# A change to a kernel

A Trainium2 kernel in raw Bass. Each change is traced through the code before it is run; then its result is given, and at the end why.

## The inputs

From the reference program:

~~~python
kernel_name = 'mk_gnn_resnorm_d4_gnn_r8_f2c5f4'
~~~

The reference program's inputs, by name, type and shape:

~~~text
x: float32 [12500, 64]
src: int32 [200000]
dst: int32 [200000]
edge_attr_64: float32 [200000, 64]
edge_type_8: int32 [200000]
edge_weight: float32 [200000]
L0_gnn_W_self: float32 [64, 64]
L0_gnn_W_neigh: float32 [64, 64]
L0_gnn_bias: float32 [64]
L1_gnn_W1: float32 [64, 64]
L1_gnn_b1: float32 [64]
L1_gnn_W2: float32 [64, 64]
L1_gnn_b2: float32 [64]
L2_gnn_W: float32 [64, 128]
L2_gnn_b: float32 [64]
L2_gnn_gamma: float32 [64]
L2_gnn_beta: float32 [64]
L3_gnn_W_self: float32 [64, 64]
L3_gnn_b_self: float32 [64]
L3_gnn_W: float32 [8, 64, 64]
L3_gnn_att_src: float32 [8, 64]
L3_gnn_att_dst: float32 [8, 64]
L3_gnn_bias: float32 [8, 64]
~~~

## The kernel

This version passes the check below. Parts that the changes do not touch are left out, as marked.

~~~python
import concourse.bass as bass
from concourse import mybir
from contextlib import ExitStack
N, E, D, R = 12500, 200000, 64, 8
P, S = 125, 8
GE = P * S
G = E // GE
Q = 4
IT = G // Q
W = 128
NW = -(-N // W)
NP = NW * W
FW = 32
BT = 7
NB = NW // BT
BC = BT * W
HB = BC // 2
TAIL = N - (NB - 1) * BC
TAIL_TILES, TAIL_ROWS = TAIL // W, TAIL % W
HROW = 72
T = E // P
SG = 100
# ... lines 23 to 28 left out
def program(nc, x, src_p, dst_p, type_p, weight_p, dst_f, type_f, edge_attr, weights, out):
    f32, i32, i16, bf16 = mybir.dt.float32, mybir.dt.int32, mybir.dt.int16, mybir.dt.bfloat16
    ALU, ACT, AX = mybir.AluOpType, mybir.ActivationFunctionType, mybir.AxisListType
    dram = lambda n, s, d=f32: nc.dram_tensor(n, s, d, kind="Internal").ap()
# ... lines 33 to 38 left out
    alpha_d = dram("alpha_d", (E,))
    run_out_d, run_in_d = dram("run_out_d", (2, P, 2 * R + 2)), dram("run_in_d", (2, P, 2 * R))
    with ExitStack() as ctx:
        sb = lambda n, s, d=f32: ctx.enter_context(nc.sbuf_tensor(n, s, d))
        ps = lambda n, s: ctx.enter_context(nc.psum_tensor(n, s, f32))
        sem = lambda n: ctx.enter_context(nc.semaphore(n))
        ident, iota = sb("ident", [128, 128]), sb("iota", [128, W])
        fine_col, node_col = sb("fine_col", [128, NP // FW]), sb("node_col", [128, NW])
        rel_col = sb("rel_col", [128, R])
        wt = {n: sb("w_" + n, list(s)) for n, s in WEIGHTS}
        wn66, wj66 = sb("wn66", [D + 2, D + 2]), sb("wj66", [D + 2, D])
        wd65, wself65 = sb("wd65", [65, D]), sb("wself65", [65, D])
        sdw, brow = sb("sdw", [D, 2 * R]), sb("brow", [1, D])
        eps_col = sb("eps_col", [128, 1])
        idx = sb("idx", [P, Q, S], i32)
        gat = sb("gat", [P, Q, S, HROW])
# ... lines 55 to 69 stand in the diff
        wint = sb("wint", [1, 3, G], i32)
        xs, xd = sb("xs", [128, 2, BT, D]), sb("xd", [128, 2, BT, D + 1])
        stage, xt = sb("stage", [128, 2, BC]), sb("xt", [65, 2, BC])
        ya, yb, yo = sb("ya", [128, BT, D]), sb("yb", [128, BT, D]), sb("yo", [128, 2, BT, D])
        r1, r2 = sb("r1", [128, BT]), sb("r2", [128, BT])
        sd, self_w = sb("sd", [128, BT, 2 * R]), sb("self_w", [128, BT, R])
        bn, bnm = sb("bn", [D, 25, 6]), sb("bnm", [D, 6])
        trip_flat = trip[0:P, :, :, :].rearrange("p g s c -> p (g s c)")
        scan_flat = trip_s[0:P, :, :].rearrange("p t c -> p (t c)")
        dtab3 = trip_s[:, :, :].rearrange("p t c -> p (t c)").bitcast(bf16)[:, 0:NW * 6 * R]\
            .rearrange("p (w c k r) -> p w c k r", w=NW, c=2, k=3)
        src_i, type_i, dst_i = [trip_flat.bitcast(i32)[:, k * T:(k + 1) * T] for k in range(3)]
        dstn_i = scan_flat.bitcast(i32)[:, 0:T]
# ... lines 83 to 90 stand in the diff
        scan_dst_i, scan_type_i = fwd.bitcast(i32), rtype.bitcast(i32)
        run_row = gat[0:1, :, :, :].rearrange("a q s c -> a (q s c)")[:, 0:P * (2 * R + 2)]\
            .rearrange("a (p c) -> a p c", p=P)
        carry_row = ea[0:1, :, :, :].rearrange("a q s d -> a (q s d)")[:, 0:P * 2 * R].rearrange("a (p c) -> a p c", p=P)
        init_row = oh[0:1, :, :, :].rearrange("a u s w -> a (u s w)")[:, 0:P * 2 * R].rearrange("a (p c) -> a p c", p=P)
        score, gap, self_score, self_gap = trip_s[0:P, :, 0], trip_s[0:P, :, 1], trip_s[0:P, :, 2], off
        oht_tile = oht[:, :].rearrange("n (p s) -> n p s", s=S)
        p_sum, p_tr = ps("p_sum", [128, 2, 512]), ps("p_tr", [128, 2, 512])
        p_a, p_b = ps("p_a", [128, 2, 512]), ps("p_b", [128, 2, 512])
        p_tr_flat = p_tr[:, :, :].rearrange("p a c -> p (a c)")
        s_load = [sem(f"s_load{k}") for k in range(6)]
# ... lines 102 to 106 left out
        s_gat = [sem(f"s_gat{q}") for q in range(Q)]
        s_free = [sem(f"s_free{q}") for q in range(Q)]
        s_ea = [sem(f"s_ea{q}") for q in range(Q)]
        s_hest = [sem(f"s_hest{q}") for q in range(Q)]
        s_held = [sem(f"s_held{q}") for q in range(Q)]
        s_pre, s_msg = sem("s_pre"), sem("s_msg")
        s_oh = [[sem(f"s_oh{n}_{h}") for h in range(2)] for n in range(5)]
        s_agg = [sem(f"s_agg{n}") for n in range(5)]
        s_sum = [sem(f"s_sum{n}") for n in range(5)]
        s_acc, s_scan_copy = sem("s_acc"), sem("s_scan_copy")
# ... lines 117 to 120 left out
        s_ein, s_eout, s_alpha, s_alphad, s_alphal = [sem(n) for n in
                                                      ("s_ein", "s_eout", "s_alpha", "s_alphad", "s_alphal")]
        NS = 6
        s_tail = sem("s_tail")
        s_xs = [sem(f"s_xs{u}") for u in range(2)]
        s_xfree = [sem(f"s_xfree{n}") for n in range(NS)]
        s_tr = {n: sem(f"s_tr{n}") for n in (0, 1, 2, 4, 5)}
        s_stage = {n: sem(f"s_stage{n}") for n in (0, 1, 2, 4, 5)}
        s_mid = {n: sem(f"s_mid{n}") for n in (1, 2, 3, 5)}
# ... lines 130 to 132 left out
        s_y = {n: sem(f"s_y{n}") for n in (0, 1, 3, 4, 5)}
        s_yst = [sem(f"s_yst{u}") for u in range(2)]
        s_yfree = {n: sem(f"s_yfree{n}") for n in (0, 1, 3, 4, 5)}
        s_table = sem("s_table")
# ... lines 137 to 142 stand in the diff
        block = ctx.enter_context(nc.Block())
        class Chain:
            def __init__(self, eng, s):
                self.eng, self.s, self.n = eng, s, 0
            def start(self):
                self.eng.sem_clear(self.s)
                self.n = 0
            def add(self, ins):
                ins.then_inc(self.s, 1)
                self.n += 1
# ... lines 153 to 157 left out
        def wait_reg(eng, s, v):
            eng.wait_ge(s, v)
            eng.sem_inc(s_turn, 1)
        def group_windows(eng, table, g):
            v = eng.value_load(win[0:1, table, bass.ds(g, 1)], min_val=0, max_val=(NW * G << 16) - 1)
            return eng.snap((v >> 7) & 511), eng.snap((v & 127) + 1), eng.snap(v >> 16)
        def within(v, most):
            return nc.s_assert_within(v, 0, most, skip_runtime_bounds_check_because=(
                "a group's last window holds its largest dst, which is below N"))
        def two_step(eng, first, second):
            def snap(v):
                return v if isinstance(v, int) else eng.snap(v)
            first(0, 0, 0)
            with eng.Fori(0, NI - 1) as it:
                first(it, 1, snap(it * 2 + 1))
                second(it, 0, snap(it * 2))
                first(snap(it + 1), 0, snap(it * 2 + 2))
                second(it, 1, snap(it * 2 + 1))
            first(NI - 1, 1, NB - 1)
            for u in range(2):
                second(NI - 1, u, NB - 2 + u)
        def rows(table, b):
# ... lines 180 to 185 stand in the diff
        Y = {0: x1_d, 1: x2_d, 3: x3_d, 5: out}
        NI = NB // 2
        stored = {0: 0, 1: 1, 3: 2, 4: 3, 5: 4}
        @block.sync
        def _(sp):
# ... lines 191 to 197 stand in the diff
            sp.dma_start(type_i, type_p.rearrange(flat)).then_inc(s_load[4], 16)
            sp.dma_start(dstn_i, dst_f.rearrange("(p t) -> p t", p=P)).then_inc(s_load[5], 16)
            for name, _ in WEIGHTS:
# ... lines 201 to 207 left out
            sp.dma_start(key_d.rearrange(flat), src_i).then_inc(s_keyst, 16)
            sp.dma_start(dst16_d.rearrange("(p t) -> p t", p=P), dst16).then_inc(s_keyst, 16)
            def refill(n, q, it, source):
                wait_reg(sp, s_free[q], it + (2 + IT * n))
                sp.dma_start(idx[:, q, :], source[:, bass.ds(it * Q + (Q + q), 1), :]
                             .rearrange("p a s -> p (a s)")).then_inc(s_idx[q], 16)
            def first_indices(n, source):
                for q in range(Q):
                    sp.wait_ge(s_free[q], IT * n + 1)
                    sp.dma_start(idx[:, q, :], source[:, q, :]).then_inc(s_idx[q], 16)
            def dense_io(n):
                r0 = (NB - 1) * BC
                def load(u, b):
                    sp.dma_start(xs[:, u, :, :], rows(X[n], b)).then_inc(s_xs[u], 16)
                def load_last():
# ... lines 223 to 227 left out
                    sp.dma_start(xs[:, 1, 0:TAIL_TILES, :], x[r0:r0 + TAIL_TILES * W, :]
                                 .rearrange("(t p) d -> p t d", p=W)).then_inc(s_xs[1], 16)
# ... lines 230 to 243 left out
                def turn(it, final):
                    for u in range(2):
# ... lines 246 to 251 left out
                        wait_reg(sp, s_xfree[n], b + 3)
# ... lines 253 to 256 left out
                        if n != 2:
                            wait_reg(sp, s_yst[u], it * 16 + 16 * (1 + NI * stored[n]))
                            sp.sem_inc(s_yfree[n], 1)
                if n:
                    sp.wait_ge(s_xfree[n - 1], NB + 2)
# ... lines 262 to 276 left out
                for u in range(2):
                    sp.wait_ge(s_yst[u], 16 * NI * (1 + stored[n]))
# ... lines 279 to 323 left out
            sp.dma_start(trip_d.rearrange("(g p e) -> p g e", g=G, p=P),
                         trip[0:P, :, :, :].rearrange("p g s c -> p g (s c)")).then_inc(s_tripd, 16)
# ... lines 326 to 335 left out
                             init_row.rearrange("a p c -> a (p c)")).then_inc(s_rund, 16)
                sp.wait_ge(s_rund, 64 * k + 48)
                sp.dma_start(run_in[:, :], run_in_d[k, :, :]).then_inc(s_rund, 16)
# ... lines 339 to 345 stand in the diff
            with sp.Fori(0, IT - 1) as it:
                for q in range(Q):
                    wait_reg(sp, s_free[q], it + (2 + 4 * IT))
                    sp.dma_start(he_slot[q], he_d[bass.ds(it * Q + (Q + q), 1), :, :]
                                 .rearrange("a p e -> (a p) e")).then_inc(s_held[q], 16)
            dense_io(5)
        @block.gpsimd
        def _(pool):
# ... lines 354 to 358 left out
            nc.gpsimd.iota(iota[:, :], pattern=[[1, W]], base=0, channel_multiplier=0, **exact).then_inc(s_const, 1)
# ... lines 360 to 363 left out
            nc.gpsimd.iota(rel_col[:, :], pattern=[[1, R]], base=0, channel_multiplier=0, **exact).then_inc(s_const, 1)
            def gather_pass(n, table, width):
                with pool.Fori(0, IT) as it:
                    for q in range(Q):
                        wait_reg(pool, s_idx[q], it * 16 + 16 * (1 + IT * n))
                        wait_reg(pool, s_free[q], it + (1 + IT * n))
                        for s in range(S):
# ... lines 371 to 373 left out
                            ).then_inc(s_gat[q], 16)
            gather_pass(0, x, D)
            for n, table in ((1, x1_d), (2, x2_d)):
                pool.wait_ge(s_table, n)
                gather_pass(n, table, D)
# ... lines 379 to 394 stand in the diff
                wait_reg(act, s_sqrt_in[n], b * per + (k + 1))
                if k == per - 1:
                    nc.scalar.activation(r2[:, :], r2[:, :], ACT.Sqrt, bias=eps_col[:, 0:1], scale=1.0 / D)\
                        .then_inc(s_sqrt[n], 1)
                else:
                    nc.scalar.activation(r1[:, :], r1[:, :], ACT.Sqrt).then_inc(s_sqrt[n], 1)
            act.wait_ge(s_vconst, 2)
            act.wait_ge(s_sum[0], 1)
# ... lines 403 to 415 left out
            with act.Fori(0, IT) as it:
                for q in range(Q):
                    wait_reg(act, s_pre, it * Q + (q + 1))
                    nc.scalar.activation(msg[:, q % 2, :, 0:D], ea[:, q, :, :], ACT.Relu).then_inc(s_msg, 1)
                    wait_reg(act, s_msg, it * Q + (G + q + 1))
                    act.sem_inc(s_free[q], 1)
            def hidden(it, u, b):
                wait_reg(act, s_mid[1], b + 1)
                for h, bank in ((0, p_a), (1, p_b)):
                    ins = nc.scalar.activation(xt[0:D, u, h * HB:(h + 1) * HB], bank[0:D, u, 0:HB], ACT.Relu,
                                               bias=wt["b1"][:, 0:1])
                ins.then_inc(s_act[1], 1)
# ... lines 428 to 438 left out
            def scale_shift(it, u, b):
                wait_reg(act, s_mid[3], b + 1)
# ... lines 441 to 444 left out
            with act.Fori(0, NI) as it:
                for u in range(2):
# ... lines 447 to 451 left out
                    for t in range(u, BT, 2):
                        m = (BT * u + t) // 2
                        wait_reg(act, s_h[0][0], it * BT + (m + 1))
                        nc.scalar.activation(hst[:, u, t, :, 0:D],
                                             p_a[:, 0, :].rearrange("p (r d) -> p r d", r=R), ACT.Copy)\
                            .then_inc(s_hc[0][0], 1)
                    wait_reg(act, s_hc[0][0], it * BT + (m + 2))
                    act.sem_inc(s_act[4], 1)
            act.wait_ge(s_zero, 2)
            def free_slot(q, it):
                wait_reg(act, s_scan_copy, it * Q + (q + 1))
                wait_reg(act, s_hest[q], it * 16 + 16)
                act.sem_inc(s_free[q], 1)
            with act.Fori(0, IT) as it:
                for q in range(Q):
                    wait_reg(act, s_gat[q], it * 128 + 128 * (1 + 3 * IT))
                    act.dma_start(he_d[bass.ds(it * Q + q, 1), :, :].rearrange("a p e -> (a p) e"),
                                  gat[:, q, :, :].rearrange("p s c -> p (s c)")).then_inc(s_hest[q], 16)
                    nc.scalar.activation(trip[0:P, bass.ds(it * Q + q, 1), :, 0].rearrange("p a s -> p (a s)"),
                                         gat[:, q, :, D], ACT.Copy).then_inc(s_scan_copy, 1)
# ... lines 472 to 474 left out
            act.wait_ge(s_scan_copy, G)
            act.sem_inc(s_trip, 1)
            for k, (dst, srcv) in enumerate(((score, gap), (self_score, self_gap))):
                act.wait_ge(s_ein, k + 1)
                nc.scalar.activation(dst, srcv, ACT.Exp).then_inc(s_eout, 1)
# ... lines 480 to 482 left out
        def _(pe):
            pe.wait_ge(s_const, 2)
            pe.wait_ge(s_cols, 1)
            for c in range(4):
                for a in range(2):
                    at = (c % 2) * G + a * SG
                    ins = nc.tensor.matmul(p_a[0:1, c // 2, at:at + SG], wcols[:, c, a:a + 1], ident[0:SG, 0:SG],
# ... lines 490 to 492 left out
            for r in range(R):
                ins = nc.tensor.matmul(p_b[0:D, 0, 2 * r:2 * r + 2], wt["wrt"][:, r * D:(r + 1) * D],
# ... lines 495 to 498 left out
            def sum_pass(n, width, ready, lhs):
                with pe.Fori(0, IT) as it:
                    for q in range(Q):
                        _, cnt, cum = group_windows(pe, 0, it * Q + q)
                        ready(it, q)
                        with pe.Fori(0, cnt) as k:
                            for s in range(S):
                                if s % (S // 2) == 0:
                                    pe.wait_ge(s_oh[n][s // (S // 2)], cum + k + 1)
                                ins = nc.tensor.matmul(p_sum[0:width, 0, 0:W], lhs(q, s), oh[:, 0, s, :],
                                                       start=(s == 0), stop=(s == S - 1))
                            ins.then_inc(s_agg[n], 1)
            def transposes(n, width, src):
                for t in range(BT):
                    ins = nc.tensor.transpose(p_tr[0:width, t // 4, (t % 4) * W:(t % 4 + 1) * W], src(t), ident[:, :])
# ... lines 514 to 516 left out
            sum_pass(0, D + 2, lambda it, q: wait_reg(pe, s_msg, it * Q + (q + 1)), lambda q, s: msg[:, q % 2, s, 0:D + 2])
            with pe.Fori(0, NI) as it:
                for u in range(2):
                    b = pe.snap(it * 2 + u)
                    wait_reg(pe, s_xs[u], it * 16 + 16 * (1 + NI * 0))
# ... lines 522 to 524 left out
                    wait_reg(pe, s_xfree[0], b + 1)
                    for t in range(BT):
                        nc.tensor.matmul(p_a[:, u, t * D:(t + 1) * D], tile(xt, u, t, D + 1), wt["ws65"][:, :],
                                         start=True, stop=True)
                        ins = nc.tensor.matmul(p_b[:, u, t * 66:(t + 1) * 66], tile(stage, u, t, 66), wn66[:, :],
                                               start=True, stop=True)
                    ins.then_inc(s_mm[0], 1)
            sum_pass(1, D, lambda it, q: wait_reg(pe, s_msg, it * Q + (G + q + 1)), lambda q, s: msg[:, q % 2, s, 0:D])
            def layer1(it, u, b):
                wait_reg(pe, s_xs[u], it * 16 + 16 * (1 + NI * 1))
# ... lines 535 to 537 left out
                wait_reg(pe, s_xfree[1], b + 1)
                for h, bank in ((0, p_a), (1, p_b)):
                    ins = nc.tensor.matmul(bank[0:D, u, 0:HB], wt["w1"][:, :],
                                           stage[0:D, u, h * HB:(h + 1) * HB], start=True, stop=True)
                ins.then_inc(s_mid[1], 1)
            def layer2(it, u, b):
                wait_reg(pe, s_act[1], b + 1)
                for t in range(BT):
                    ins = nc.tensor.matmul(p_a[:, u, t * D:(t + 1) * D], tile(xt, u, t, D + 1),
                                           wt["w2b"][:, :], start=True, stop=True)
                ins.then_inc(s_mm[1], 1)
            two_step(pe, layer1, layer2)
            sum_pass(2, D, lambda it, q: wait_reg(pe, s_gat[q], it * 128 + 128 * (1 + 2 * IT)),
                     lambda q, s: gat[:, q, s, 0:D])
            pe.wait_ge(s_sum[2], 1)
            with pe.Fori(0, NI) as it:
                for u in range(2):
# ... lines 555 to 559 left out
                    wait_reg(pe, s_mid[2], b + 1)
                    for h, bank in ((0, p_a), (1, p_b)):
                        nc.tensor.matmul(bank[0:D, u, 0:HB], wd65[:, :], stage[0:D + 1, u, h * HB:(h + 1) * HB],
                                         start=True, stop=False)
                        ins = nc.tensor.matmul(bank[0:D, u, 0:HB], wj66[:, :], sum_t[0:D + 2, nodes(b, HB, h * HB)],
                                               start=False, stop=True)
                    ins.then_inc(s_mm[2], 1)
            with pe.Fori(0, NI) as it:
                for u in range(2):
                    b = pe.snap(it * 2 + u)
                    wait_reg(pe, s_mid[3], b + 3)
                    wait_reg(pe, s_xfree[3], b + 1)
                    for t in range(BT):
                        ins = nc.tensor.transpose(p_b[:, u, t * D:(t + 1) * D], tile(xt, u, t, D), ident[0:D, 0:D])
                    ins.then_inc(s_mm[3], 1)
            with pe.Fori(0, NI) as it:
                for u in range(2):
                    b = pe.snap(it * 2 + u)
                    wait_reg(pe, s_xs[u], it * 16 + 16 * (1 + NI * 4))
# ... lines 579 to 581 left out
                    wait_reg(pe, s_xfree[4], b + 1)
# ... lines 583 to 585 left out
                    for t in range(BT):
                        k, m = (BT * u + t) % 2, (BT * u + t) // 2
                        wait_reg(pe, s_hc[0][k], it * BT + (m + 1))
                        ins = nc.tensor.matmul(p_a[:, k, :], tile(xt, u, t, D), wt["wcat"][:, :],
                                               start=True, stop=True)
                        ins.then_inc(s_h[0][k], 1)
                    wait_reg(pe, s_h[0][k], it * BT + (m + 1))
                    pe.sem_inc(s_mm[4], 1)
            with pe.Fori(0, IT) as it:
                for q in range(Q):
                    first, cnt, cum = group_windows(pe, 1, it * Q + q)
                    with pe.Fori(0, cnt) as k:
                        wait_reg(pe, s_oh[3][0], cum + k + 1)
                        w = within(first + k, NW - 1)
                        table = dtab3[:, bass.ds(w, 1), :, :, :].rearrange("p a c k r -> p (a c k r)")
                        for s in range(S):
# ... lines 602 to 609 stand in the diff
                    wait_reg(pe, s_xs[u], it * 16 + 16 * (1 + NI * 5))
                    wait_reg(pe, s_stage[5], b + 1)
                    transposes(5, D, lambda t: xs[:, u, t, :])
                    wait_reg(pe, s_stage[5], b + 2)
                    wait_reg(pe, s_xfree[5], b + 1)
                    for t in range(BT):
                        nc.tensor.matmul(p_a[:, u, t * D:(t + 1) * D], tile(xt, u, t, D + 1), wself65[:, :],
                                         start=True, stop=True)
                        ins = nc.tensor.matmul(p_b[:, u, t * HROW:(t + 1) * HROW], tile(stage, u, t, HROW),
                                               ident[0:HROW, 0:HROW], start=True, stop=True)
                    ins.then_inc(s_mid[5], 1)
                    for t in range(BT):
                        k, m = (BT * u + t) % 2, (BT * u + t) // 2
                        wait_reg(pe, s_hc[1][k], it * BT + (m + 1))
                        ins = nc.tensor.matmul(p_sum[:, k, :], tile(xt, u, t, D), wt["wcat"][:, :],
                                               start=True, stop=True)
                        ins.then_inc(s_h[1][k], 1)
                    wait_reg(pe, s_h[1][k], it * BT + (m + 1))
                    pe.sem_inc(s_mm[5], 1)
        @block.vector
# ... lines 630 to 637 stand in the diff
                for s in group:
                    dve.sem_inc(s, credit)
            for s in (s_tr[2], s_mid[2], s_mid[3]):
                dve.sem_inc(s, 2)
            for n in range(2):
                for k in range(2):
                    dve.sem_inc(s_hc[n][k], 1)
# ... lines 645 to 647 left out
            vec.memset(msg[:, :, :, D + 1], 1.0).then_inc(s_vconst, 1)
            vec.memset(xs[:, :, :, :], 0.0).then_inc(s_vconst, 1)
            ch.start()
            dve.wait_ge(s_load[0], 16)
# ... lines 652 to 654 left out
            for table, shift in ((0, 5), (1, 7)):
                lo, steps = ends_i[:, 2, :], ends_i[:, 3, :]
                ch(vec.tensor_single_scalar(lo, ends_i[:, 0, :], shift, op=ALU.arith_shift_right))
                ch(vec.tensor_copy(wcols[:, 2 * table, :], lo))
                ch(vec.scalar_tensor_tensor(out=steps, in0=wcols[:, 2 * table, :], scalar=-float(1 << shift),
                                            in1=ends_g[:, 1, :], op0=ALU.mult, op1=ALU.add))
                ch(vec.tensor_single_scalar(steps, steps, 7, op=ALU.arith_shift_right))
# ... lines 662 to 668 stand in the diff
            for table in range(2):
                first, more, before, upto_g = (wrows[:, 2 * table, :], wrows[:, 2 * table + 1, :],
                                               wrows[:, 4, :], wrows[:, 5, :])
                ch(vec.tensor_scalar_add(upto_g, more, 1.0))
                ch(vec.tensor_tensor_scan(before, wones[:, :], upto_g, 0.0, ALU.mult, ALU.add))
                ch(vec.tensor_tensor(before, before, upto_g, ALU.subtract))
                for c, rowv in enumerate((first, more, before)):
                    ch.add(vec.tensor_copy(wint[:, c, :], rowv))
                ch.wait()
# ... lines 678 to 684 stand in the diff
            ch.add(vec.tensor_copy(wn66[:, :], ident[0:D + 2, 0:D + 2]))
            ch(vec.memset(wj66[:, :], 0.0))
            ch.add(vec.tensor_copy(wj66[0:D, :], wt["wj"][:, :]))
            ch.add(vec.tensor_tensor(wd65[0:D, :], wt["wi"][:, :], wt["wj"][:, :], ALU.subtract))
# ... lines 689 to 692 left out
            dve.wait_ge(s_sdw, 1)
            ch(vec.tensor_copy(sdw[:, :].rearrange("d (c r) -> d c r", c=2),
                               p_b[0:D, 0, 0:2 * R].rearrange("d (r c) -> d c r", c=2)))
# ... lines 696 to 707 stand in the diff
                    half = S // 2
                    for h in range(2):
                        dst = dstf[:, bass.ds(g, 1), h * half:(h + 1) * half].rearrange("p a s -> p (a s)")
                        vec.scalar_tensor_tensor(
                            out=oh[:, 0, h * half:(h + 1) * half, :], in0=bc(dst.unsqueeze(2), P, half, W),
                            scalar=fine_col[0:P, bass.ds(at, 1)], in1=bc(iota[0:P, :].unsqueeze(1), P, half, W),
                            op0=ALU.subtract, op1=ALU.is_equal).then_inc(s_oh[n][h], 1)
# ... lines 715 to 720 stand in the diff
                with dve.Fori(0, IT) as it:
                    for q in range(Q):
                        g = it * Q + q
                        first, cnt, cum = group_windows(dve, 0, g)
                        prepare(it, q, g)
                        sum_windows(n, width, g, first, cnt, cum)
# ... lines 727 to 750 stand in the diff
                ch(vec.tensor_tensor(ya[:, :, :], ya[:, :, :], bc(r2[:, :].unsqueeze(2), 128, BT, D), ALU.subtract))
                ch(vec.tensor_tensor(yb[:, :, :], ya[:, :, :], ya[:, :, :], ALU.mult))
                ch(vec.tensor_reduce(out=r2[:, :], in_=yb[:, :, :], op=ALU.add, axis=AX.X))
                dve.sem_inc(s_sqrt_in[n], 1)
                wait_reg(dve, s_sqrt[n], b * (2 if n == 0 else 1) + (2 if n == 0 else 1))
                ch(vec.reciprocal(r2[:, :], r2[:, :]))
                wait_reg(dve, s_yfree[n], b + 1)
                vec.tensor_tensor(yo[:, u, :, :], ya[:, :, :], bc(r2[:, :].unsqueeze(2), 128, BT, D), ALU.mult)\
                    .then_inc(s_y[n], 1)
                wait_reg(dve, s_y[n], b + 1)
# ... lines 761 to 767 stand in the diff
                    ch.start()
                    wait_reg(dve, s_mm[0], b + 3)
                    own, nb = bank(p_a, u, D), bank(p_b, u, D + 2)
                    ch.add(vec.tensor_copy(deg[:, bass.ds(b * BT, BT)], nb[:, :, D + 1]))
                    ch(vec.tensor_scalar_max(r1[:, :], nb[:, :, D], 1e-8))
# ... lines 773 to 782 left out
                    wait_reg(dve, s_xs[u], it * 16 + 16 * (1 + NI * 0))
                    ch(vec.tensor_tensor(ya[:, :, :], ya[:, :, :], xs[:, u, :, :], ALU.add))
                    dve.sem_inc(s_xfree[0], 1)
                    layer_norm(0, b, u)
            def prepare1(it, q, g):
                wait_reg(dve, s_gat[q], it * 128 + 128 * (1 + IT))
                wait_reg(dve, s_ea[q], it * 16 + 16)
                vec.tensor_tensor(ea[:, q, :, :], ea[:, q, :, :], gat[:, q, :, 0:D], ALU.add).then_inc(s_pre, 1)
# ... lines 791 to 795 left out
            def finish(n, p):
                def residual(it, u, b):
                    ch.start()
                    wait_reg(dve, s_mm[n], b + 3)
                    wait_reg(dve, s_xs[u], it * 16 + 16 * (1 + NI * n))
                    ch(vec.tensor_tensor(ya[:, :, :], bank(p, u, D), xs[:, u, :, :], ALU.add))
                    dve.sem_inc(s_xfree[n], 1)
# ... lines 803 to 807 left out
            sum_pass(2, D, prepare2, lambda q: dve.sem_inc(s_free[q], 1))
            def scale_rows(it, u, b):
                wait_reg(dve, s_xs[u], it * 16 + 16 * (1 + NI * 2))
# ... lines 811 to 816 left out
                dve.sem_inc(s_xfree[2], 1)
            def keep_h(it, u, b):
                wait_reg(dve, s_mm[2], b + 3)
                vec.tensor_copy(sum_t[0:D, nodes(b, HB)], p_a[0:D, u, 0:HB])
                vec.tensor_copy(sum_t[0:D, nodes(b, HB, HB)], p_b[0:D, u, 0:HB]).then_inc(s_mid[2], 1)
            two_step(dve, scale_rows, keep_h)
            dve.wait_ge(s_mid[2], NB + 2)
# ... lines 824 to 835 left out
            def leaky(it, u, b):
                wait_reg(dve, s_act[3], b + 1)
                vec.scalar_tensor_tensor(out=xt[0:D, u, :], in0=stage[0:D, u, :], scalar=0.01,
                                         in1=stage[0:D, u, :], op0=ALU.mult, op1=ALU.max).then_inc(s_mid[3], 1)
            two_step(dve, leaky, finish(3, p_b))
            ch.start()
            dve.wait_ge(s_y[3], NB)
# ... lines 843 to 845 left out
            with dve.Fori(0, NI) as it:
                for u in range(2):
# ... lines 848 to 850 left out
                    for t in range(1 - u, BT, 2):
                        m = (BT * u + t) // 2
                        wait_reg(dve, s_h[0][1], it * BT + (m + 1))
                        vec.tensor_copy(hst[:, u, t, :, 0:D], p_a[:, 1, :].rearrange("p (r d) -> p r d", r=R))\
                            .then_inc(s_hc[0][1], 1)
                    wait_reg(dve, s_mm[4], b + 3)
                    ch(vec.tensor_copy(sd[:, :, :], bank(p_sum, u, 2 * R)))
                    dve.sem_inc(s_xfree[4], 1)
                    table = dtab[:, bass.ds(b * BT, BT), :]
# ... lines 860 to 864 left out
                    wait_reg(dve, s_hc[0][1], it * BT + (m + 2))
# ... lines 866 to 868 left out
            table = dtab[:, :, :].rearrange("p w (c r) -> p w c r", c=2)
# ... lines 870 to 889 left out
            for m_ in masks:
                ch.add(vec.tensor_scalar(m_, m_, 1.0, BIG, ALU.subtract, ALU.mult))
            ch.add(vec.tensor_copy(runs[:, 2 * R:2 * R + 2], ends[:, :]))
            ch.wait()
            with dve.Fori(0, IT) as it:
                for q in range(Q):
# ... lines 896 to 902 stand in the diff
                        w = dve.snap(within(first + k, NW - 1))
                        ch2 = Chain(dve, s_vch)
                        ch2.start()
                        vec.tensor_scalar(oht[:, 0:GE], drow[:, q % 2, :], node_col[:, bass.ds(w, 1)], None,
                                          ALU.is_equal).then_inc(s_oh[3][0], 1)
                        wait_reg(dve, s_agg[3], cum + k + 1)
# ... lines 909 to 915 stand in the diff
                    dve.sem_inc(s_drused, 1)
            dve.sem_inc(s_trip, 1)
            ch.start()
# ... lines 919 to 997 left out
            with dve.Fori(0, R) as r:
# ... lines 999 to 1007 left out
                ch2(vec.scalar_tensor_tensor(out=fwd, in0=rtype, scalar=rel_col[0:P, bass.ds(r, 1)], in1=fwd,
                                             op0=ALU.is_equal, op1=ALU.mult))
                ch2(vec.tensor_tensor(best, best, fwd, ALU.add))
            ch.start()
            ch(vec.reciprocal(best, best))
# ... lines 1013 to 1043 stand in the diff
    from concourse.bass_utils import run_bass_kernel_spmd
    nc = bacc.Bacc("TRN2", target_bir_lowering=False, num_devices=1)
    arrays = {}
    def given(name, a):
# ... lines 1048 to 1072 left out
~~~

## The check

Each version is built for the chip and then run in the instruction-level simulator with its race detector on. The run must end, and the outputs must be finite and agree with the reference within bounds. A version can fail by a data race, a semaphore race, a deadlock, NaN or inf, wrong values, a read of memory that it has not written, or a refusal by the build. The simulator fills memory that was never written with NaN and refuses most reads of bytes that still belong to an earlier tile.

## Change 1, to the kernel above

~~~diff
--- before.py
+++ after.py
@@ -55,15 +55,15 @@
         ea = sb("ea", [P, Q, S, D])
         msg = sb("msg", [P, 2, S, HROW])
         oh = sb("oh", [P, 2, S, W])
-        dstf, edge_w, typef = sb("dstf", [P, G, S]), sb("edge_w", [P, G, S]), sb("typef", [P, G, S])
+        dstf, edge_w, typef = [sb(n, [P, G + 1, S]) for n in ("dstf", "edge_w", "typef")]
         trip, trip_s = sb("trip", [128, G, S, 3]), sb("trip_s", [128, T, 3])
         drow, oht = sb("drow", [128, 2, GE], i16), sb("oht", [128, S * W], bf16)
-        toh, sel, sel2 = sb("toh", [P, S, R]), sb("sel", [P, S, 2, 3 * R]), sb("sel2", [P, S, 2])
+        toh, sel, sel2 = sb("toh", [P, 2, S, R]), sb("sel", [P, S, 2, 3 * R]), sb("sel2", [P, S, 2])
         ends, runs, run_in = sb("ends", [P, 2]), sb("runs", [P, 2 * R + 2]), sb("run_in", [P, 2 * R])
         sum_t = sb("sum_t", [128, NP + W - FW])
         deg = sb("deg", [128, NW])
         dtab = sb("dtab", [128, NW, 2 * R])
-        win = sb("win", [1, 2, G], i32)
+        win = sb("win", [1, 2, G + 1], i32)
         link_row = sb("link_row", [1, 4, P + 1])
         ends_g, ends_i = sb("ends_g", [SG, 2, 2]), sb("ends_i", [SG, 4, 2], i32)
         wcols, wrows, wones = sb("wcols", [SG, 4, 2]), sb("wrows", [1, 6, G]), sb("wones", [1, G])
@@ -83,8 +83,9 @@
         dst16 = scan_flat[:, 2 * T:2 * T + T // 2].bitcast(i16)
         stat_i = oh[0:SG, :, :, :].rearrange("p a s w -> p (a s w)")[:, 0:2 * GE].bitcast(i32)
         stat_i = stat_i.rearrange("p (a e) -> p a e", a=2)
-        self_h = trip[:, :, :, :].rearrange("p g s c -> p (g s c)")[:, 0:BT * R * D]\
-            .rearrange("p (t r d) -> p t r d", t=BT, r=R)
+        self_h = [flat[:, 0:BT * R * D].rearrange("p (t r d) -> p t r d", t=BT, r=R)
+                  for flat in (trip[:, :, :, :].rearrange("p g s c -> p (g s c)"),
+                               trip_s[:, :, :].rearrange("p t c -> p (t c)"))]
         hst = sum_t[:, 0:2 * BT * R * HROW].rearrange("p (u t r c) -> p u t r c", u=2, t=BT, r=R)
         rtype, brk_f, brk_b, lead, trail, val, fwd = [sum_t[0:P, k * T:(k + 1) * T] for k in range(7)]
         bwd, best, off = [trip_flat[:, k * T:(k + 1) * T] for k in range(3)]
@@ -137,6 +138,8 @@
         s_bn, s_bnr, s_bnc = sem("s_bn"), sem("s_bnr"), sem("s_bnc")
         s_h = [[sem(f"s_h{n}_{k}") for k in range(2)] for n in range(2)]
         s_hc = [[sem(f"s_hc{n}_{k}") for k in range(2)] for n in range(2)]
+        s_more = sem("s_more")
+        s_group = sem("s_group")
         s_self, s_selfsum = sem("s_self"), sem("s_selfsum")
         s_vch, s_pch = sem("s_vch"), sem("s_pch")
         s_turn = sem("s_turn")
@@ -180,6 +183,10 @@
             return table[bass.ds(b * BC, BC), :].rearrange("(t p) d -> p t d", p=W)
         def of_group(buf, g):
             return buf[:, bass.ds(g, 1), :].rearrange("p a s -> p (a s)")
+        def bc(ap, *shape):
+            return ap.to_broadcast(list(shape))
+        def by_tile(ap, width):
+            return bc(ap.unsqueeze(2), P, S, width)
         def nodes(b, width=BC, at=0):
             return bass.ds(b * BC + at, width)
         X = [x, x1_d, x2_d, x2_d, x3_d, x3_d]
@@ -191,7 +198,7 @@
             flat = "p g s -> p (g s)"
             sp.dma_start(stat_i, dst_f.rearrange("(a g e) -> g a e", a=2, g=SG)).then_inc(s_load[0], 16)
             sp.dma_start(dst_i, dst_p.rearrange(flat)).then_inc(s_load[1], 16)
-            sp.dma_start(edge_w[:, :, :].rearrange(flat), weight_p.rearrange(flat)).then_inc(s_load[2], 16)
+            sp.dma_start(edge_w[:, 0:G, :].rearrange(flat), weight_p.rearrange(flat)).then_inc(s_load[2], 16)
             for q in range(Q):
                 sp.dma_start(idx[:, q, :], src_p[:, q, :]).then_inc(s_idx[q], 16)
             sp.dma_start(src_i, src_p.rearrange(flat)).then_inc(s_load[3], 16)
@@ -339,7 +346,7 @@
             sp.wait_ge(s_alpha, 1)
             sp.dma_start(alpha_d.rearrange("(p t) -> p t", p=P), val).then_inc(s_alphad, 16)
             sp.wait_ge(s_alphad, 16)
-            sp.dma_start(edge_w[:, :, :], alpha_d.rearrange("(g p s) -> p g s", g=G, p=P)).then_inc(s_alphal, 16)
+            sp.dma_start(edge_w[:, 0:G, :], alpha_d.rearrange("(g p s) -> p g s", g=G, p=P)).then_inc(s_alphal, 16)
             he_slot = [gat[:, q, :, :].rearrange("p s c -> p (s c)") for q in range(Q)]
             for q in range(Q):
                 sp.dma_start(he_slot[q], he_d[q, :, :]).then_inc(s_held[q], 16)
@@ -379,16 +386,30 @@
             pool.wait_ge(s_table, 4)
             pool.wait_ge(s_keyst, 32)
             gather_pass(3, rel_d, HROW)
-            with pool.Fori(0, NB) as b:
-                wait_reg(pool, s_self, b + 1)
-                width = R * D // 2
-                v = self_h[:, :, :, :].rearrange("p t r d -> p t (r d)")
-                for step in range(3):
-                    nc.gpsimd.tensor_tensor(v[:, :, 0:width], v[:, :, 0:width], v[:, :, width:2 * width], ALU.add)\
-                        .then_inc(s_pch, 1)
-                    wait_reg(pool, s_pch, b * 3 + (step + 1))
-                    width //= 2
-                pool.sem_inc(s_selfsum, 1)
+            pool.wait_ge(s_alphal, 16)
+            with pool.Fori(0, IT) as it:
+                for q in range(Q):
+                    g = it * Q + q
+                    alpha = of_group(edge_w, g)
+                    wait_reg(pool, s_group, it * Q + (q + 1))
+                    wait_reg(pool, s_held[q], it * 16 + 16)
+                    nc.gpsimd.tensor_tensor(msg[:, q % 2, :, 0:D], gat[:, q, :, 0:D], by_tile(alpha, D), ALU.mult)
+                    wait_reg(pool, s_oh[4][0], it * Q + (q + 1))
+                    nc.gpsimd.tensor_tensor(msg[:, q % 2, :, D:HROW], toh[:, q % 2, :, :], by_tile(alpha, R), ALU.mult)\
+                        .then_inc(s_msg, 1)
+                    wait_reg(pool, s_msg, it * Q + (2 * G + q + 1))
+                    pool.sem_inc(s_free[q], 1)
+            with pool.Fori(0, NI) as it:
+                for u in range(2):
+                    wait_reg(pool, s_self, it * 2 + (u + 1))
+                    width = R * D // 2
+                    v = self_h[u].rearrange("p t r d -> p t (r d)")
+                    for step in range(3):
+                        nc.gpsimd.tensor_tensor(v[:, :, 0:width], v[:, :, 0:width], v[:, :, width:2 * width], ALU.add)\
+                            .then_inc(s_pch, 1)
+                        wait_reg(pool, s_pch, it * 6 + (u * 3 + step + 1))
+                        width //= 2
+                    pool.sem_inc(s_selfsum, 1)
         @block.scalar
         def _(act):
             def square_root(n, b, k, per):
@@ -602,8 +623,22 @@
                             ins = nc.tensor.matmul(p_sum[:, 0, s * 6 * R:(s + 1) * 6 * R], oht_tile[:, :, s], table,
                                                    start=True, stop=True)
                         ins.then_inc(s_agg[3], 1)
-            sum_pass(4, HROW, lambda it, q: wait_reg(pe, s_msg, it * Q + (2 * G + q + 1)),
-                     lambda q, s: msg[:, q % 2, s, :])
+            with pe.Fori(0, IT) as it:
+                for q in range(Q):
+                    u = q % 2
+                    def window(ready):
+                        for s in range(S):
+                            if s % (S // 2) == 0:
+                                ready(s // (S // 2))
+                            ins = nc.tensor.matmul(p_sum[0:HROW, u, 0:W], msg[:, u, s, :], oh[:, u, s, :],
+                                                   start=(s == 0), stop=(s == S - 1))
+                        ins.then_inc(s_agg[4], 1)
+                    _, cnt, cum = group_windows(pe, 0, it * Q + q)
+                    wait_reg(pe, s_msg, it * Q + (2 * G + q + 1))
+                    window(lambda h: wait_reg(pe, s_oh[4][h], it * Q + (q + 1)))
+                    with pe.If(cnt > 1):
+                        with pe.Fori(1, cnt) as k:
+                            window(lambda h: None if h else wait_reg(pe, s_more, cum + k + 1))
             with pe.Fori(0, NI) as it:
                 for u in range(2):
                     b = pe.snap(it * 2 + u)
@@ -630,8 +665,6 @@
         def _(dve):
             ch = Chain(dve, s_vch)
             vec = nc.vector
-            def bc(ap, *shape):
-                return ap.to_broadcast(list(shape))
             for q in range(Q):
                 dve.sem_inc(s_free[q], 1)
             for group, credit in ((s_xfree, 2), (s_mm, 2), (s_stage.values(), 1), (s_yfree.values(), 2)):
@@ -662,7 +695,9 @@
                 ch(vec.tensor_copy(wcols[:, 2 * table + 1, :], steps))
             dve.sem_inc(s_cols, 1)
             dve.wait_ge(s_load[1], 16)
-            vec.tensor_copy(dstf[:, :, :].rearrange("p g s -> p (g s)"), dst_i)
+            vec.memset(dstf[:, G, :], 0.0)
+            vec.memset(win[:, :, G], 0)
+            vec.tensor_copy(dstf[:, 0:G, :].rearrange("p g s -> p (g s)"), dst_i)
             dve.wait_ge(s_rows, 1)
             ch(vec.tensor_copy(wrows[:, 0:2, :], p_a[0:1, 0, 0:2 * G].rearrange("a (c g) -> a c g", c=2)))
             ch(vec.tensor_copy(wrows[:, 2:4, :], p_a[0:1, 1, 0:2 * G].rearrange("a (c g) -> a c g", c=2)))
@@ -678,7 +713,7 @@
                 ch(vec.tensor_single_scalar(wint[:, 0, :], wint[:, 0, :], 7, op=ALU.logical_shift_left))
                 ch(vec.tensor_single_scalar(wint[:, 2, :], wint[:, 2, :], 16, op=ALU.logical_shift_left))
                 ch(vec.tensor_tensor(wint[:, 0, :], wint[:, 0, :], wint[:, 1, :], ALU.bitwise_or))
-                ch(vec.tensor_tensor(win[:, table, :], wint[:, 0, :], wint[:, 2, :], ALU.bitwise_or))
+                ch(vec.tensor_tensor(win[:, table, 0:G], wint[:, 0, :], wint[:, 2, :], ALU.bitwise_or))
             dve.sem_inc(s_win, 1)
             dve.wait_ge(s_const, 6)
             dve.wait_ge(s_wload, 16 * len(WEIGHTS))
@@ -696,12 +731,11 @@
             dve.wait_ge(s_load[3], 16)
             dve.wait_ge(s_load[4], 16)
             dve.wait_ge(s_load[5], 16)
-            ch.add(vec.tensor_copy(typef[:, :, :].rearrange("p g s -> p (g s)"), type_i))
+            vec.memset(typef[:, G, :], 0.0)
+            ch.add(vec.tensor_copy(typef[:, 0:G, :].rearrange("p g s -> p (g s)"), type_i))
             ch.add(vec.scalar_tensor_tensor(out=src_i, in0=src_i, scalar=float(R), in1=type_i, op0=ALU.mult, op1=ALU.add))
             ch(vec.tensor_copy(dst16, dstn_i))
             dve.sem_inc(s_key, 1)
-            def by_tile(ap, width):
-                return bc(ap.unsqueeze(2), P, S, width)
             def sum_windows(n, width, g, first, cnt, cum):
                 with dve.Fori(0, cnt) as k:
                     at = dve.snap(within(first + k * (W // FW), (N - 1) // FW))
@@ -715,6 +749,47 @@
                     wait_reg(dve, s_agg[n], cum + k + 1)
                     part = sum_t[0:width, bass.ds(at * FW, W)]
                     vec.tensor_tensor(part, part, p_sum[0:width, 0, 0:W], ALU.add).then_inc(s_acc, 1)
+            def piped_pass(width):
+                half = S // 2
+                def one_hot(u, g, at, h, dones):
+                    dst = dstf[:, bass.ds(g, 1), h * half:(h + 1) * half].rearrange("p a s -> p (a s)")
+                    ins = vec.scalar_tensor_tensor(
+                        out=oh[:, u, h * half:(h + 1) * half, :], in0=bc(dst.unsqueeze(2), P, half, W),
+                        scalar=fine_col[0:P, bass.ds(at, 1)], in1=bc(iota[0:P, :].unsqueeze(1), P, half, W),
+                        op0=ALU.subtract, op1=ALU.is_equal)
+                    if dones[h] is not None:
+                        ins.then_inc(dones[h], 1)
+                def add(u, at, done):
+                    wait_reg(dve, s_agg[4], done)
+                    part = sum_t[0:width, bass.ds(at * FW, W)]
+                    vec.tensor_tensor(part, part, p_sum[0:width, u, 0:W], ALU.add).then_inc(s_acc, 1)
+                def first_window(u, g):
+                    at = within(group_windows(dve, 0, g)[0], (N - 1) // FW)
+                    vec.tensor_tensor(toh[:, u, :, :], by_tile(of_group(typef, g), R),
+                                      bc(rel_col[0:P, :].unsqueeze(1), P, S, R), ALU.is_equal)
+                    for h in range(2):
+                        one_hot(u, g, at, h, s_oh[4])
+                for _ in range(2):
+                    dve.sem_inc(s_group, 1)
+                ch.start()
+                ch(vec.memset(sum_t[0:width, :], 0.0))
+                first_window(0, 0)
+                with dve.Fori(0, IT) as it:
+                    for q in range(Q):
+                        g = it * Q + q
+                        first, cnt, cum = group_windows(dve, 0, g)
+                        first_window(1 - q % 2, g + 1)
+                        wait_reg(dve, s_oh[4][1], it * Q + (q + 2))
+                        add(q % 2, within(first, (N - 1) // FW), cum + 1)
+                        dve.sem_inc(s_more, 1)
+                        with dve.If(cnt > 1):
+                            with dve.Fori(1, cnt) as k:
+                                at = dve.snap(within(first + k * (W // FW), (N - 1) // FW))
+                                for h in range(2):
+                                    one_hot(q % 2, g, at, h, (None, s_more))
+                                add(q % 2, at, cum + k + 1)
+                        dve.sem_inc(s_group, 1)
+                vec.memset(r1[:, :], 0.0).then_inc(s_sum[4], 1)
             def sum_pass(n, width, prepare, done=None):
                 ch.start()
                 ch(vec.memset(sum_t[0:max(width, D + 2), :], 0.0))
@@ -727,24 +802,14 @@
                         if done:
                             done(q)
                 vec.memset(r1[:, :], 0.0).then_inc(s_sum[n], 1)
-            def weighted(n):
-                landed, per, base = (s_gat, 16 * S, 0) if n == 0 else (s_held, 16, 0)
-                count = 0 if n == 0 else 2 * G
-                def prepare(it, q, g):
-                    wait_reg(dve, landed[q], it * per + per)
-                    w = of_group(edge_w, g)
-                    if n == 0:
-                        vec.tensor_copy(msg[:, q % 2, :, D], w)
-                    else:
-                        ch.start()
-                        ch(vec.tensor_tensor(toh[:, :, :], by_tile(of_group(typef, g), R),
-                                             bc(rel_col[0:P, :].unsqueeze(1), P, S, R), ALU.is_equal))
-                        vec.tensor_tensor(msg[:, q % 2, :, D:HROW], toh[:, :, :], by_tile(w, R), ALU.mult)
-                    vec.tensor_tensor(msg[:, q % 2, :, 0:D], gat[:, q, :, 0:D], by_tile(w, D), ALU.mult)\
-                        .then_inc(s_msg, 1)
-                    wait_reg(dve, s_msg, it * Q + (count + q + 1))
-                    dve.sem_inc(s_free[q], 1)
-                return prepare
+            def weighted(it, q, g):
+                wait_reg(dve, s_gat[q], it * 16 * S + 16 * S)
+                w = of_group(edge_w, g)
+                vec.tensor_copy(msg[:, q % 2, :, D], w)
+                vec.tensor_tensor(msg[:, q % 2, :, 0:D], gat[:, q, :, 0:D], by_tile(w, D), ALU.mult)\
+                    .then_inc(s_msg, 1)
+                wait_reg(dve, s_msg, it * Q + (q + 1))
+                dve.sem_inc(s_free[q], 1)
             def layer_norm(n, b, u):
                 ch(vec.tensor_reduce(out=r2[:, :], in_=ya[:, :, :], op=ALU.add, axis=AX.X))
                 ch(vec.tensor_scalar(r2[:, :], r2[:, :], 1.0 / D, None, ALU.mult))
@@ -761,7 +826,7 @@
             def bank(p, u, width):
                 return p[:, u, 0:BT * width].rearrange("p (t d) -> p t d", t=BT)
             dve.wait_ge(s_load[2], 16)
-            sum_pass(0, D + 2, weighted(0))
+            sum_pass(0, D + 2, weighted)
             with dve.Fori(0, NI) as it:
                 for u in range(2):
                     b = dve.snap(it * 2 + u)
@@ -896,7 +961,7 @@
                     g = it * Q + q
                     first, cnt, cum = group_windows(dve, 1, g)
                     ch.start()
-                    ch(vec.tensor_tensor(toh[:, :, :], by_tile(of_group(typef, g), R),
+                    ch(vec.tensor_tensor(toh[:, 0, :, :], by_tile(of_group(typef, g), R),
                                          bc(rel_col[0:P, :].unsqueeze(1), P, S, R), ALU.is_equal))
                     wait_reg(dve, s_drow[q % 2], it * 32 + 16 * (1 + q // 2))
                     with dve.Fori(0, cnt) as k:
@@ -909,7 +974,7 @@
                         ch2(vec.tensor_tensor(
                             sel[:, :, :, :].rearrange("p s c (k r) -> p s (c k) r", k=3),
                             p_sum[0:P, 0, 0:S * 6 * R].rearrange("p (s c r) -> p s c r", s=S, c=6),
-                            bc(toh[:, :, :].unsqueeze(2), P, S, 6, R), ALU.mult))
+                            bc(toh[:, 0, :, :].unsqueeze(2), P, S, 6, R), ALU.mult))
                         ch2(vec.tensor_reduce(out=sel2[:, :, :], in_=sel[:, :, :, :], op=ALU.add, axis=AX.X))
                         part = trip[0:P, bass.ds(g, 1), :, 1:3].rearrange("p a s c -> p (a s) c")
                         ch2(vec.tensor_tensor(part, part, sel2[:, :, :], ALU.add))
@@ -1013,31 +1078,33 @@
             ch(vec.tensor_tensor(val, score, best, ALU.mult))
             dve.sem_inc(s_alpha, 1)
             dve.wait_ge(s_alphal, 16)
-            sum_pass(4, HROW, weighted(4))
-            with dve.Fori(0, NI) as it:
-                for u in range(2):
-                    b = dve.snap(it * 2 + u)
-                    ch.start()
-                    wait_reg(dve, s_mid[5], b + 1)
-                    own, nb = bank(p_a, u, D), bank(p_b, u, HROW)
-                    ch(vec.tensor_scalar(self_w[:, :, :], nb[:, :, D:HROW], -1.0, 1.0, ALU.mult, ALU.add))
-                    for t in range(BT):
-                        k, m = (BT * u + t) % 2, (BT * u + t) // 2
-                        wait_reg(dve, s_h[1][k], it * BT + (m + 1))
-                        vec.tensor_tensor(self_h[:, t, :, :], p_sum[:, k, :].rearrange("p (r d) -> p r d", r=R),
-                                          bc(self_w[:, t, :].unsqueeze(2), 128, R, D), ALU.mult)\
-                            .then_inc(s_hc[1][k], 1)
-                    for k in range(2):
-                        m = (BT * u + BT - 1 - (BT * u + BT - 1 + k) % 2) // 2
-                        wait_reg(dve, s_hc[1][k], it * BT + (m + 2))
-                    dve.sem_inc(s_self, 1)
-                    wait_reg(dve, s_xs[u], it * 16 + 16 * (1 + NI * 5))
-                    ch(vec.tensor_tensor(ya[:, :, :], xs[:, u, :, :], own, ALU.add))
-                    ch(vec.tensor_tensor(ya[:, :, :], ya[:, :, :], nb[:, :, 0:D], ALU.add))
-                    dve.sem_inc(s_xfree[5], 1)
-                    wait_reg(dve, s_selfsum, b + 1)
-                    ch(vec.tensor_tensor(ya[:, :, :], ya[:, :, :], self_h[:, :, 0, :], ALU.add))
-                    layer_norm(5, b, u)
+            piped_pass(HROW)
+            def scale_self(it, u, b):
+                ch.start()
+                wait_reg(dve, s_mid[5], b + 1)
+                nb = bank(p_b, u, HROW)
+                ch(vec.tensor_scalar(self_w[:, :, :], nb[:, :, D:HROW], -1.0, 1.0, ALU.mult, ALU.add))
+                for t in range(BT):
+                    k, m = (BT * u + t) % 2, (BT * u + t) // 2
+                    wait_reg(dve, s_h[1][k], it * BT + (m + 1))
+                    vec.tensor_tensor(self_h[u][:, t, :, :], p_sum[:, k, :].rearrange("p (r d) -> p r d", r=R),
+                                      bc(self_w[:, t, :].unsqueeze(2), 128, R, D), ALU.mult)\
+                        .then_inc(s_hc[1][k], 1)
+                for k in range(2):
+                    m = (BT * u + BT - 1 - (BT * u + BT - 1 + k) % 2) // 2
+                    wait_reg(dve, s_hc[1][k], it * BT + (m + 2))
+                dve.sem_inc(s_self, 1)
+            def finish5(it, u, b):
+                ch.start()
+                own, nb = bank(p_a, u, D), bank(p_b, u, HROW)
+                wait_reg(dve, s_xs[u], it * 16 + 16 * (1 + NI * 5))
+                ch(vec.tensor_tensor(ya[:, :, :], xs[:, u, :, :], own, ALU.add))
+                ch(vec.tensor_tensor(ya[:, :, :], ya[:, :, :], nb[:, :, 0:D], ALU.add))
+                dve.sem_inc(s_xfree[5], 1)
+                wait_reg(dve, s_selfsum, b + 1)
+                ch(vec.tensor_tensor(ya[:, :, :], ya[:, :, :], self_h[u][:, :, 0, :], ALU.add))
+                layer_norm(5, b, u)
+            two_step(dve, scale_self, finish5)
 def kernel(**inputs):
     import numpy as np
     import concourse.bacc as bacc
~~~

### Trace

1. Hunks in order.
- SBUF: `dstf`, `edge_w`, `typef` gain a row (G+1 = 201), `toh` gets two slots, `win` gets a column.
- `self_h` becomes two views, in `trip` and in `trip_s`.
- New semaphores are `s_more` and `s_group`. `bc` and `by_tile` move up to shared scope.
- Sync: both `edge_w` DMAs are cut to `0:G`.
- Pool: it now makes pass 4's `msg` and frees `gat`. Its self-sum loop alternates on u.
- PE: pass 4 uses `p_sum` bank u and `oh[:, u]`, with an `If` for extra windows.
- DVE: pad memsets, `piped_pass`, a `weighted` for pass 0 only, `toh[:, 0]` in pass 3, and `two_step(dve, scale_self, finish5)`.

2. Space and pad. Growth is 3·32 + 256 + 8 = 360 bytes per partition. A rough sum of the printed tensors is near 200,000 bytes plus the left-out `WEIGHTS`, of which wrt and wcat take 2,048 each. A guess of 8,000 bytes for the weights gives about 208,000 against about 212,800. The exact total cannot be formed, and the growth is small. Constants: G = 200, IT = 50, NB = 14, NI = 7. At it=49, q=3, `first_window(1 - q % 2, g + 1)` reads row 200 of `dstf`, `typef` and `win`. `vec.memset(dstf[:, G, :], 0.0)`, `vec.memset(win[:, :, G], 0)` and `vec.memset(typef[:, G, :], 0.0)` write those bytes. The win memset precedes chained DVE work and `s_win`. Row 200 of `edge_w` is never written, but Pool's g stops at 199.

3. Pool, group g. Could `msg[:, g%2]` be overwritten while PE reads it? `wait_reg(pool, s_group, it * Q + (q + 1))` asks for g+1. With two credits that means groups 0 to g-2 have ended. Each end follows the `s_agg[4]` wait of that group's last window, so PE's reads are finished. At g=0 and 1 the credits suffice, and `s_alphal` comes after all earlier users. The first multiply has no increment of its own. Each Q7 core does its share in order, so the second's completion covers it.

4. `toh`. Pool reads slot g%2 after `s_oh[4][0]` >= g+1. The one-hot that gives that count sits behind the `toh` write on DVE's FIFO. DVE rewrites the other slot for g+1 in trip g, and its last reader was Pool at g-1. DVE has already waited on `s_agg[4]` for g-1, and PE issued that window only after `s_msg` for g-1. Ordered.

5. `s_msg` and `s_free`. Passes 0 and 1 give 2G = 400, and pass 2 adds none. Group 0 waits for 401 on PE and Pool, group 199 for 600. Pool's `s_free[q]` follows that wait, so sync refills `gat` after the read. Act's pass-3 increments precede the alpha chain.

6. PE windows. Let cum=10, cnt=3. All earlier groups have given `s_more` one per window, so it is 10. DVE adds window one at `s_agg[4]` >= 11, then `sem_inc` makes 11. The k=1 half-1 one-hot makes 12 and PE waits `cum + k + 1` = 12; k=2 needs 13. Could the sequencer's early `sem_inc` release PE while the add still reads bank u? It gives only 11. The count 12 comes from a vector instruction behind that add. The `oh` overwrite is also safe, since 11 windows are complete. With cnt=1 both `If`s skip and counts stay aligned.

7. Next use of bank u, by group g+2. PE needs `s_oh[4][h]` >= g+3. These one-hots are issued in trip g+1, after every add of group g on the strict FIFO, so the bank has been read. While DVE reads bank u, PE may write only bank 1-u. No same-bank collision arises.

8. `sum_t` windows can overlap between adds, and the Trainium skill's VectorE page warns that a same-engine read after write is unsafe without a semaphore. Between groups, `wait_reg(dve, s_oh[4][1], it * Q + (q + 2))` waits for an instruction issued after the preceding add: for g=0 the count is 2, for g=199 it is 201, and 201 increments exist. Between extra windows the path one-hot, `s_more`, PE, `s_agg[4]` does the same. The first add follows a chained memset.

9. Is there a cycle in pass 4? DVE issues g+1's one-hot without needing Pool. Pool at g needs groups up to g-2, PE at g needs Pool and DVE, and DVE's add needs PE. No edge returns.

10. Final loop, `self_h`. Each view needs 7·512 = 3584 words, and both parents hold 4800. `trip_s` last carried `score` and `self_score`; `val` was formed from them before `s_alpha`, and pass-3 PE reads ended earlier. `scale_self` of b+2 comes after `finish5` of b, which waited for `s_selfsum` >= b+1. Pool's `s_pch` target it*6+u*3+step+1 equals 3b+step+1, ending at 42.

11. PSUM and credits. DVE order is first(0), first(1), second(0), first(2). PE at b=2 needs `s_xfree[5]` >= 3, which is two credits plus second(0), ahead of first(2). At b=13 it needs 14, given by second(11), before first(13). `own` and `nb` stay live until the increment in `finish5`. The `s_h` and `s_hc` formulas keep their counts with literal it, and `self_w` is consumed before the next overwrite.

12. `p_sum` changeover. The last add reads bank 1, and `s_sum[4]` rides on a later memset. PE's final loop waits for `s_stage[5]` >= 2, from Act. Act's lines 480 to 482 are left out, so its wait on `s_sum[4]` is not visible.

13. The same hidden lines matter for order. DVE now waits for `s_mid[5]` of b+1 before asking for the root of b. PE gives that only after Act's stage b+1. Would Act be stuck in `square_root(5, b, ...)`? With a plain loop on Act it would be; with stage(b+1) before root(b), as `two_step` orders it, nothing waits in a circle. Only about two body lines are hidden, which fits a wait plus one call and is too short for an explicit nested loop. A helper with a plain loop remains possible, and no printed line decides it.

14. Operands. Pool's tensors are all SBUF, fp32, with a zero-step broadcast, and no PSUM. DVE's adds have one PSUM input. Final xs, y and layer-norm waits keep their counts; sync stores y(b) after `finish5(b)`.

15. Weighing. Printed lines show no race, bad count or unwritten read. The riskiest new access is the overlapping `sum_t` add across groups, closed by the `s_oh[4][1]` wait. The leading doubt is Act's hidden order, which would hang at b=0. The forecast is a pass.

Verdict before the run: it passes the check (chance of passing: 77 in 100).

### Result

The version passed the check.

## Why change 1 passed

A near version failed with a data race:

~~~text
RaceCondition: Single-core race (core 0)
READ(sum_t) without proper synchronization with prior op WRITE(sum_t) which is DVE instruction #4885, but this READ is only synchronized with DVE instructions through #4884.
Prior Instruction I-6240 : DVE TensorTensor out=[dt.float32@sum_t_set:R[DVE_tmp_6249][[12640, 72], [1, 128]]] in=[dt.float32@sum_t_set:R[DVE_tmp_6249][[12640, 72], [1, 128]], dt.float32@p_sum_set:[[1024, 72], [1, 128]]] op=AluOpType.add  update:S[s_acc]++1
[cut]
~~~

From that version to this one:

~~~diff
--- before.py
+++ after.py
@@ -780,4 +780,5 @@
                         first, cnt, cum = group_windows(dve, 0, g)
                         first_window(1 - q % 2, g + 1)
+                        wait_reg(dve, s_oh[4][1], it * Q + (q + 2))
                         add(q % 2, within(first, (N - 1) // FW), cum + 1)
                         dve.sem_inc(s_more, 1)
~~~

The easiest place to break is the accumulation into `sum_t`. Windows of neighbouring groups can overlap, and `part` is read and written at a register-held column. In `piped_pass`, group g+1's one-hots are issued before group g's add. The next add's wait on `s_agg[4]` therefore leads back only to a vector instruction older than that add. `wait_reg(dve, s_oh[4][1], it * Q + (q + 2))` repairs this. For it=0, q=0 it asks for 2, and for it=49, q=3 for 201. That increment rides on a one-hot issued after the preceding add, so its completion covers the add. Extra windows get the same cover through `s_more`, PE and `s_agg[4]`.

The near version differs by that line alone. Its message names the prior write as DVE #4885, the add with `update:S[s_acc]++1`, and says that the read is synchronized only through #4884. Likely #4884 is the last one-hot before that add, and the reader the next group's add, which the cut text does not show.

The deciding rule: to the race detector a same-engine read after write on the vector engine needs a wait or an explicit drain; the Trainium skill's VectorE page warns of the same hazard, and names a semaphore or an intervening operation as what removes it on the chip. The message gives no credit for the operations in between. Two one-hots and the `toh` compare lie between the group adds, so whether the near version would give stale sums on a chip was not run.

The trace in hindsight. Step 8 decided it: it names the overlapping adds, the line and the counts 2 and 201, which recount correctly, and the near run confirms that the line is needed. Steps 3 to 7 and 9 to 11 also recount: `s_msg` runs from 401 to 600, `s_pch` ends at 42, and PE at b=13 needs 14 from two credits and twelve finished blocks. 

Step 2 rests on a guessed size for the weights. Steps 12 and 13 rest on left-out Act lines. "Only about two body lines are hidden" does follow from the print, since lines 480 to 482 must also hold the decorator of `def _(pe)`, but what those lines call is a guess. The pass settles those doubts for the checker: the tensors fit, Act's order does not hang, and no race was reported at the `p_sum` changeover.

To carry over. When an accumulation loop is pipelined so that the next group's operands are produced before the current add, check that each add into overlapping `sum_t` columns still waits, directly or through another engine's wait (as through `s_more`, PE and `s_agg[4]`), on a semaphore whose increment rides on the previous add itself or on a vector instruction (not a bare `sem_inc`) issued after it, or has an explicit drain before it.
